# A change to a kernel

A Trainium2 kernel in Tile for eight cores. Each change is traced through the code before it is run; then its result is given, and at the end why.

## The inputs

From the reference program:

~~~python
kernel_name = 'mk_flamingo_gated_d1_seqx_r4_3920bf'
~~~

The reference program's inputs, by name, type and shape, before any split over the cores:

~~~text
x: bfloat16 [8, 100, 512]
ctx_2048: bfloat16 [8, 361, 512]
g_xattn: bfloat16 [1]
g_ffn: bfloat16 [1]
L0_xattn_Wq: bfloat16 [512, 512]
L0_xattn_bq: bfloat16 [512]
L0_xattn_Wkv: bfloat16 [512, 1024]
L0_xattn_bkv: bfloat16 [1024]
L0_xattn_Wp: bfloat16 [512, 512]
L0_xattn_bp: bfloat16 [512]
L0_ffn_Wg: bfloat16 [16, 512]
L0_ffn_W1: bfloat16 [16, 352, 512]
L0_ffn_W3: bfloat16 [16, 352, 512]
L0_ffn_W2: bfloat16 [16, 512, 352]
L0_ffn_Ws1: bfloat16 [704, 512]
L0_ffn_Ws3: bfloat16 [704, 512]
L0_ffn_Ws2: bfloat16 [512, 704]
~~~

## The kernel

This version passes the check below.

~~~python
import math
from contextlib import ExitStack
import numpy as np
import concourse.bass as bass
import concourse.tile as tile
from concourse import mybir
AF = mybir.ActivationFunctionType
ALU = mybir.AluOpType
AX = mybir.AxisListType
ET = mybir.EngineType
F32 = mybir.dt.float32
BF = mybir.dt.bfloat16
FH = mybir.dt.float16
I16 = mybir.dt.int16
ALLC = ("core_a", "core_b", "hbm")
GROUPS = [list(range(8))]
T = 100
TH = (64, 36)
NH = (512, 288)
M = 361
NK = 8 * M
NKP = 23 * 128
LN255 = math.log(255.0)
LHI = float(np.float16(LN255))
LLO = float(np.float16(LN255 - LHI))
MAGIC = 1536.0
def input_shard_spec():
    return {
        "x": (ALLC, None, None),
        "ctx_2048": (ALLC, None, None),
        "L0_ffn_W1": (ALLC, None, None),
        "L0_ffn_W3": (ALLC, None, None),
        "L0_ffn_W2": (ALLC, None, None),
        "L0_ffn_Ws1": (ALLC, None),
        "L0_ffn_Ws3": (ALLC, None),
        "L0_ffn_Ws2": (None, ALLC),
    }
class Runner:
    def __init__(self, gen, now):
        self.gen, self.ready, self.done = gen, now, False
    def run(self, now):
        while not self.done and self.ready <= now:
            try:
                self.ready = max(self.ready, now - 0.7) + next(self.gen)
            except StopIteration:
                self.done = True
    def finish(self):
        for _ in self.gen:
            pass
        self.done = True
def kernel(tc, ins, outs):
    nc = tc.nc
    ins = {k: (v if isinstance(v, bass.AP) else v[tuple(slice(None) for _ in v.shape)]) for k, v in ins.items()}
    out = outs[0][:, :, :]
    V, S, G, PE, SY = nc.vector, nc.scalar, nc.gpsimd, nc.tensor, nc.sync
    sel_np = np.zeros((8, 16, 2, 128), np.float32)
    for r in range(8):
        for e in range(2):
            sel_np[r, 2 * r + e, e, :] = 0.5
    sel_dram = nc.inline_tensor(sel_np.reshape(8, 16 * 256), "selhot")
    pid = nc.gpsimd.partition_id()
    with ExitStack() as es:
        P = es.enter_context(tc.sbuf_pool(name="persist", bufs=1))
        la_es = ExitStack()
        LA = la_es.enter_context(tc.sbuf_pool(name="loads", bufs=1))
        cin = ins["ctx_2048"].rearrange("b m c -> (b m) c")
        xin = ins["x"].rearrange("b m c -> (b m) c")
        row = lambda ap: ap.rearrange("(o n) -> o n", o=1)
        cond = LA.tile([128, 3, 512], BF, name="cond")
        SY.dma_start(out=cond[:, 0:2, :], in_=cin[0:256, :].rearrange("(t p) c -> p t c", p=128))
        nc.scalar.dma_start(out=cond[0:105, 2, :], in_=cin[256:361, :])
        xs = P.tile([T, 512], BF, name="xs")
        nc.scalar.dma_start(out=xs[:], in_=xin)
        wkv_d = ins["L0_xattn_Wkv"].rearrange("(k p) n -> p k n", p=128)
        wk = LA.tile([128, 4, 512], BF, name="wk")
        wv = LA.tile([128, 4, 512], BF, name="wv")
        wq = LA.tile([128, 4, 512], BF, name="wq")
        SY.dma_start(out=wk[:], in_=wkv_d[:, :, 0:512])
        brow = P.tile([1, 2048], BF, name="brow")
        nc.scalar.dma_start(out=brow[:, 512:1536], in_=row(ins["L0_xattn_bkv"]))
        nc.scalar.dma_start(out=brow[:, 0:512], in_=row(ins["L0_xattn_bq"]))
        SY.dma_start(out=wq[:], in_=ins["L0_xattn_Wq"].rearrange("(k p) n -> p k n", p=128))
        SY.dma_start(out=wv[:], in_=wkv_d[:, :, 512:1024])
        SY.dma_start(out=brow[:, 1536:2048], in_=row(ins["L0_xattn_bp"]))
        gt = P.tile([128, 2], BF, name="gt")
        SY.dma_start(out=gt[:, 0:1], in_=row(ins["g_xattn"]).to_broadcast((128, 1)))
        SY.dma_start(out=gt[:, 1:2], in_=row(ins["g_ffn"]).to_broadcast((128, 1)))
        wg = P.tile([16, 512], BF, name="wg")
        SY.dma_start(out=wg[:], in_=ins["L0_ffn_Wg"])
        xsb = P.tile([TH[1], 512], BF, name="xsb")
        SY.dma_start(out=xsb[:], in_=xin[TH[0]:T, :])
        wp = P.tile([128, 8, 512], BF, name="wp")
        SY.dma_start(out=wp[0:64], in_=ins["L0_xattn_Wp"].rearrange("(r p) n -> p r n", p=64))
        ws13n = P.tile([88, 2, 512], BF, name="ws13n")
        SY.dma_start(out=ws13n[:, 0, :], in_=ins["L0_ffn_Ws1"])
        SY.dma_start(out=ws13n[:, 1, :], in_=ins["L0_ffn_Ws3"])
        ws2n = P.tile([128, 4, 88], BF, name="ws2n")
        SY.dma_start(out=ws2n[:], in_=ins["L0_ffn_Ws2"].rearrange("(k p) i -> p k i", p=128))
        sel32 = P.tile([16, 256], F32, name="sel32")
        idf = LA.tile([128, 128], F32, name="idf")
        idb = P.tile([128, 128], BF, name="idb")
        idh = P.tile([128, 128], FH, name="idh")
        wrm = LA.tile([128, 512], BF, name="wrm")
        ones1 = P.tile([1, 512], BF, name="ones1")
        onesk = P.tile([128, 32], FH, name="onesk")
        epsn = P.tile([128, 1], F32, name="epsn")
        KVn = LA.tile([128, 3, 8, 2, 64], FH, name="KVn")
        Qn = LA.tile([T, 8, 2, 64], FH, name="Qn")
        tg = P.tile([128, 2], F32, name="tg")
        selh = P.tile([128, 2, 128], FH, name="selh")
        KT = P.tile([128, 8, M], FH, name="KT")
        VT = P.tile([64, 8, M], FH, name="VT")
        vam = P.tile([64, 8], F32, name="vam")
        vam4 = P.tile([128, 4], F32, name="vam4")
        QTs = P.tile([128, 8, T], FH, name="QTs")
        RK1 = P.tile([128, 2048], FH, name="RK1")
        RK2 = P.tile([128, NKP - 2048], FH, name="RK2")
        rk = lambda rows, a, b: RK1[rows, a:b] if a < 2048 else RK2[rows, a - 2048:b - 2048]
        RV = P.tile([64, NKP], FH, name="RV")
        rvm = P.tile([64, 8], F32, name="rvm")
        QT = P.tile([128, 8, T], FH, name="QT")
        QA = P.tile([128, 800], FH, name="QA")
        QN = P.tile([128, 800], FH, name="QN")
        QB = P.tile([128, 64], FH, name="QB")
        Mn = [P.tile([128, 128], FH, name=f"Mn{i}") for i in range(2)]
        Ms = P.tile([64, 128], FH, name="Ms")
        W13T = P.tile([128, 2, 2, 4, 256], BF, name="W13T")
        W13C = P.tile([128, 2, 2, 4, 128], BF, name="W13C")
        W2T = P.tile([128, 2, 3, 512], BF, name="W2T")
        WsC = P.tile([128, 4, 128], BF, name="WsC")
        Ws2T = P.tile([88, 512], BF, name="Ws2T")
        Ws2C = P.tile([128, 512], BF, name="Ws2C")
        WgT = P.tile([128, 4, 16], BF, name="WgT")
        hT = [P.tile([128, 7, NH[h]], BF, name=f"hT{h}") for h in range(2)]
        cT = LA.tile([128, 4, M], BF, name="cT")
        Vn = P.tile([128, 23, 64], FH, name="Vn")
        sv = P.tile([64, 4], F32, name="sv")
        OT = [P.tile([64, NH[h]], FH, name=f"OT{h}") for h in range(2)]
        RO = [P.tile([128, 8, TH[h]], FH, name=f"RO{h}") for h in range(2)]
        x2 = [P.tile([TH[h], 512], F32, name=f"x2{h}") for h in range(2)]
        xTn = [P.tile([128, 4, TH[h]], FH, name=f"xTn{h}") for h in range(2)]
        XA = [P.tile([128, 8, 4, TH[h]], FH, name=f"XA{h}") for h in range(2)]
        wT = [P.tile([16, TH[h]], FH, name=f"wT{h}") for h in range(2)]
        WA = [P.tile([128, 8, TH[h]], FH, name=f"WA{h}") for h in range(2)]
        wB = [P.tile([128, 2, NH[h]], FH, name=f"wB{h}") for h in range(2)]
        PARTS = (((0, 1, 2, 3),), ((0, 1), (2,), (3,)))
        mk = lambda nm, shape: [[P.tile(shape(h, len(cs)), BF, name=f"{nm}{h}{p}") for p, cs in enumerate(PARTS[h])] for h in range(2)]
        Y = mk("Y", lambda h, k: [128, 8, k, TH[h]])
        A2 = mk("A2", lambda h, k: [128, 8, k, TH[h]])
        x3 = [[P.tile([TH[h], 256], BF, name=f"x3{h}{p}") for p in range(2)] for h in range(2)]
        FN = [[P.tile([TH[h], 8, 256], BF, name=f"FN{h}{p}") for p in range(2)] for h in range(2)]
        def rstd(sp, mv, n):
            ve = sp.tile([128, 1], F32, tag="lnve", name="lnve")
            V.tensor_scalar(ve[0:n, :], mv, 1e-5, None, op0=ALU.add)
            rs = sp.tile([128, 1], F32, tag="lnrs", name="lnrs")
            G.tensor_tensor(rs[0:n, :], ve[0:n, :], epsn[0:n, :], op=ALU.pow)
            return rs
        with tc.sbuf_pool(name="wa", bufs=3) as wa, tc.psum_pool(name="pmm", bufs=4) as pmm, tc.psum_pool(name="ptr", bufs=3) as ptr, \
                tc.psum_pool(name="pwr", bufs=1) as po, tc.manual_schedule(engines={ET.PE, ET.Activation, ET.DVE, ET.Pool}):
            smt = lambda shape, dt, nm: ptr.tile(shape, dt, tag="tr", name=nm)
            mmt = lambda nm: pmm.tile([128, 512], F32, tag="mm", name=nm)
            warm = po.tile([128, 512], F32, tag="o", name="warm")
            def dummy(k):
                for _ in range(k):
                    PE.matmul(warm[:], wrm[:, 0:128], wrm[:], start=True, stop=True)
            V.memset(wrm[:], 0.0)
            V.memset(epsn[:], -0.5)
            G.memset(idf[:], 0.0)
            G.affine_select(out=idf[:], in_=idf[:], compare_op=ALU.not_equal, fill=1.0, base=0, pattern=[[-1, 128]], channel_multiplier=1)
            V.memset(KVn[:].rearrange("p t s h d -> p (t s h) d")[:, :, 32:64], 1.0)
            V.tensor_copy(idb[:], idf[:])
            V.tensor_copy(idh[:], idf[:])
            V.memset(ones1[:], 1.0)
            V.memset(onesk[:], 1.0)
            for tl in (WsC, Ws2C, selh, WA[0], WA[1]):
                V.memset(tl[:], 0.0)
            G.memset(Qn[:], 0.0)
            G.memset(RK2[:, NK - 2048:], 0.0)
            G.memset(RV[:, NK:NKP], 0.0)
            G.memset(QB[:], 0.0)
            G.memset(wp[64:128], 0.0)
            for h in range(2):
                G.memset(RO[h][64:128], 0.0)
            G.dma_start(out=sel32[:], in_=sel_dram[bass.ds(pid, 1), :].rearrange("o (p f) -> (o p) f", p=16))
            dummy(9)
            for t in range(3):
                n = 128 if t < 2 else 105
                pt = smt([128, 4, 128], BF, "ptb")
                for k in range(4):
                    PE.transpose(pt[:, k, 0:n], cond[0:n, t, k * 128:(k + 1) * 128], idb[0:n, 0:n])
                S.copy(cT[:, :, t * 128:t * 128 + n], pt[:, :, 0:n])
            dummy(5)
            st = wa.tile([T, 6], F32, name="lnst")
            V.bn_stats(st[:], xs[:])
            mv = wa.tile([T, 2], F32, name="lnmv")
            V.bn_aggr(mv[:], st[:])
            rs = rstd(wa, mv[:, 1:2], T)
            xn = wa.tile([T, 512], FH, name="xn")
            V.tensor_scalar(xn[:], xs[:], mv[:, 0:1], rs[0:T, :], op0=ALU.subtract, op1=ALU.mult)
            ks_ = [128, 128, 105]
            pk = [mmt("pk")[:] for _ in range(3)]
            pq = mmt("pq")[0:T, :]
            def k_mm(t):
                n = ks_[t]
                for k in range(4):
                    PE.matmul(pk[t][0:n, :], cT[:, k, t * 128:t * 128 + n], wk[:, k, :], start=(k == 0), stop=False)
                PE.matmul(pk[t][0:n, :], ones1[:, 0:n], brow[:, 512:1024], start=False, stop=True)
            k_mm(0)
            xT = wa.tile([128, 4, T], FH, name="xT")
            pt = smt([128, 8, 128], FH, "pt")
            for k in range(4):
                PE.transpose(pt[:, k, 0:T], xn[:, k * 128:(k + 1) * 128], idh[0:T, 0:T])
            S.copy(xT[:], pt[:, 0:4, 0:T])
            k_mm(1)
            for k in range(4):
                PE.matmul(pq, xT[:, k, :], wq[:, k, :], start=(k == 0), stop=False)
            PE.matmul(pq, ones1[:, 0:T], brow[:, 0:512], start=False, stop=True)
            qf = wa.tile([T, 512], F32, name="qf")
            S.copy(qf[:], pq)
            k_mm(2)
            qa = {}
            def q_red(i, src, n):
                am = wa.tile([128, 16], F32, tag="qam", name="qam", bufs=4)
                V.tensor_reduce(am[0:n, :], src.rearrange("p (h d) -> p h d", d=32), axis=AX.X, op=ALU.max, apply_absolute_value=True)
                qa[i] = [src, n, am]
            def q_sc(i, scale):
                src, n, am = qa[i]
                sc = wa.tile([128, 16], F32, tag="qsc", name="qsc", bufs=4)
                V.tensor_scalar(sc[0:n, :], am[0:n, :], scale / 127.0, 1e-8, op0=ALU.mult, op1=ALU.max)
                iv = wa.tile([128, 16], F32, tag="qiv", name="qiv", bufs=4)
                V.reciprocal(iv[0:n, :], sc[0:n, :])
                if scale != 1.0:
                    V.tensor_scalar(iv[0:n, :], iv[0:n, :], scale, None, op0=ALU.mult)
                qa[i] = [src, n, sc, iv]
            def q_round(i, E):
                src, n, sc, iv = qa[i]
                ti = wa.tile([128, 512], I16, tag="qti", name="qti", bufs=4)
                E.tensor_tensor(ti[0:n, :].rearrange("p (h d) -> p h d", d=32), src.rearrange("p (h d) -> p h d", d=32),
                                iv[0:n, :].unsqueeze(2).to_broadcast((n, 16, 32)), op=ALU.mult)
                qa[i].append(ti)
            def q_scale(i, E, dst):
                src, n, sc, iv, ti = qa[i]
                E.tensor_tensor(dst, ti[0:n, :].rearrange("p (h d) -> p h d", d=32), sc[0:n, :].unsqueeze(2).to_broadcast((n, 16, 32)), op=ALU.mult)
            kd = lambda t: KVn[0:ks_[t], t].rearrange("p s h d -> p (s h) d")[:, :, 0:32]
            def k_tr(t):
                n = ks_[t]
                ptk = smt([128, 8, 128], FH, "ptk")
                for s in range(8):
                    PE.transpose(ptk[:, s, 0:n], KVn[0:n, t, s].rearrange("p h d -> p (h d)"), idh[0:n, 0:n])
                S.copy(KT[:, :, t * 128:t * 128 + n], ptk[:, :, 0:n])
            def v_max(j, pv):
                V.tensor_reduce(vam4[:, j:j + 1], pv[:, 0:M], axis=AX.X, op=ALU.max, apply_absolute_value=True)
            def v_mm(j):
                pv = mmt("pv")
                for k in range(4):
                    PE.matmul(pv[:, 0:M], wv[:, k, j * 128:(j + 1) * 128], cT[:, k, :], start=(k == 0), stop=False)
                PE.matmul(pv[:, 0:M], brow[:, 1024 + 128 * j:1152 + 128 * j], ones1[:, 0:M], start=False, stop=True)
                return pv
            def v_ev(j, pv):
                for hh in range(2):
                    S.copy(VT[:, 2 * j + hh, :], pv[64 * hh:64 * hh + 64, 0:M])
            g8 = lambda ap: ap.rearrange("p (r f) -> p r f", r=8)
            with tc.collective(replica_groups=GROUPS, shared_outs=[RK1[:], RK2[:], QT[:], RV[:], rvm[:]], sems=6) as cc:
                a2a = "R P S F -> S P R F"
                q_red(0, pk[0], 128)
                q_sc(0, 1.0)
                q_round(0, V)
                q_red(1, pk[1], 128)
                q_scale(0, V, kd(0))
                k_tr(0)
                q_sc(1, 1.0)
                q_red(3, qf[:], T)
                q_sc(3, 1.0 / math.sqrt(32.0))
                q_round(3, G)
                q_round(1, V)
                q_scale(1, V, kd(1))
                q_scale(3, G, Qn[:].rearrange("p s h d -> p (s h) d")[:, :, 0:32])
                pv0 = v_mm(0)
                v_ev(0, pv0)
                k_tr(1)
                cc.remote_dma_broadcast_einops(g8(RK1[:]), KT[:, :, 0:256], remote_sem=cc.sems[1], rearrange=a2a)
                q_red(2, pk[2][0:105, :], 105)
                q_sc(2, 1.0)
                q_round(2, V)
                q_scale(2, V, kd(2))
                ptq = smt([128, 8, 128], FH, "ptq")
                for s in range(8):
                    PE.transpose(ptq[:, s, 0:T], Qn[:, s, :, :].rearrange("p h d -> p (h d)"), idh[0:T, 0:T])
                S.copy(QTs[:], ptq[:, :, 0:T])
                cc.remote_dma_broadcast_einops(QT[:], QTs[:], remote_sem=cc.sems[0], rearrange=a2a)
                pv1 = v_mm(1)
                v_ev(1, pv1)
                k_tr(2)
                cc.remote_dma_broadcast_einops(g8(RK2[:, 0:840]), KT[:, :, 256:361], remote_sem=cc.sems[4], rearrange=a2a)
                v_max(0, pv0)
                v_max(1, pv1)
                pv2 = v_mm(2)
                v_max(2, pv2)
                v_ev(2, pv2)
                cc.wait_inc(cc.sems[0], 16, acquire=[QT[:]])
                QAv, QNv = [a[:, 0:512].rearrange("p (r t) -> p r t", r=8) for a in (QA, QN)]
                V.tensor_copy(QAv[:, 0:2], QT[:, 0:2, 0:64])
                V.tensor_scalar(QNv[:, 0:2], QT[:, 0:2, 0:64], -1.0, None, op0=ALU.mult)
                pv3 = v_mm(3)
                v_max(3, pv3)
                for hh in range(2):
                    V.tensor_copy(VT[:, 6 + hh, :], pv3[64 * hh:64 * hh + 64, 0:M])
                for hh in range(2):
                    V.tensor_copy(vam[:].rearrange("p (j h) -> p h j", h=2)[:, hh, :], vam4[64 * hh:64 * hh + 64, :])
                V.tensor_copy(QAv[:, 2:8], QT[:, 2:8, 0:64])
                cc.remote_dma_broadcast_einops(g8(RV[:, 0:2048]), VT[:, :, 0:256], remote_sem=cc.sems[2], rearrange=a2a)
                cc.remote_dma_broadcast_einops(g8(RV[:, 2048:NK]), VT[:, :, 256:361], remote_sem=cc.sems[5], rearrange=a2a)
                cc.remote_dma_broadcast_einops(rvm[:].unsqueeze(2), vam[:].unsqueeze(2), remote_sem=cc.sems[3], rearrange=a2a)
                cc.wait_inc(cc.sems[1], 16, acquire=[RK1[:]])
                cc.wait_inc(cc.sems[4], 16, acquire=[RK2[:]])
                cc.wait_inc(cc.sems[2], 16, acquire=[RV[:]])
                cc.wait_inc(cc.sems[5], 16, acquire=[RV[:]])
                cc.wait_inc(cc.sems[3], 16, acquire=[rvm[:]])
            for mt in Mn + [Ms]:
                G.memset(mt[:], 0.0)
                for h in range(2):
                    rows = slice(0, 128) if mt is not Ms else slice(32 * h, 32 * h + 32)
                    G.memset(mt[rows, 64 * h + 34:64 * h + 35], LHI)
                    G.memset(mt[rows, 64 * h + 35:64 * h + 36], LLO)
        ps_es = ExitStack()
        psm = ps_es.enter_context(tc.psum_pool(name="psm", bufs=3))
        po = ps_es.enter_context(tc.psum_pool(name="po", bufs=1))
        pst = ps_es.enter_context(tc.psum_pool(name="pst", bufs=2))
        def small_weights(i):
            if i == 0:
                S.activation(tg[:], gt[:], AF.Tanh)
                G.tensor_copy(selh[0:16], sel32[:].rearrange("p (e f) -> p e f", e=2))
                return
            pw = pst.tile([128, 1024], BF, tag="st", name="pws")
            if i in (1, 2):
                wi = i - 1
                for k in range(4):
                    PE.transpose(pw[:, k * 88:(k + 1) * 88], ws13n[:, wi, k * 128:(k + 1) * 128], idb[0:88, 0:88])
                pv = pw[:, 0:352].rearrange("p (k i) -> p k i", k=4)
                for e in range(2):
                    V.tensor_copy(W13C[:, wi, e, :, 0:32], pv[:, :, 32 * e:32 * e + 32])
                V.tensor_copy(WsC[:, :, 32 * wi:32 * wi + 24], pv[:, :, 64:88])
            else:
                for k in range(4):
                    PE.transpose(pw[0:88, k * 128:(k + 1) * 128], ws2n[:, k, :], idb[:])
                V.tensor_scalar(Ws2T[:], pw[0:88, 0:512], 0.5, None, op0=ALU.mult)
                pw = pst.tile([128, 1024], BF, tag="st", name="pwg")
                for k in range(4):
                    PE.transpose(pw[:, k * 16:(k + 1) * 16], wg[:, k * 128:(k + 1) * 128], idb[0:16, 0:16])
                S.copy(WgT[:], pw[:, 0:64].rearrange("p (k i) -> p k i", k=4))
        la_es.close()
        tc.no_sync_barrier()
        for wi, nm in enumerate(("L0_ffn_W1", "L0_ffn_W3")):
            for e in range(2):
                SY.dma_start_transpose(out=W13T[:, wi, e], in_=ins[nm][e][0:256, :])
                SY.dma_start_transpose(out=W13C[:, wi, e, :, 32:128], in_=ins[nm][e][256:352, :])
        for e in range(2):
            SY.dma_start_transpose(out=W2T[:, e, 0:2, :], in_=ins["L0_ffn_W2"][e][:, 0:256])
            SY.dma_start_transpose(out=W2T[:, e, 2:3, :], in_=ins["L0_ffn_W2"][e][:, 224:352])
        es.enter_context(tc.manual_schedule(engines={ET.PE, ET.Activation, ET.DVE, ET.Pool}))
        wb = es.enter_context(tc.sbuf_pool(name="wb", bufs=2))
        shared = RO + XA + WA + A2[0] + A2[1] + FN[0] + FN[1]
        gate = {}
        def c_gen(h, cc, alloc):
            n = TH[h]
            xres = xs[0:n, :] if h == 0 else xsb[:]
            sm = cc.sems[5 * h:5 * h + 3]
            cc.remote_dma_broadcast_einops(RO[h][0:64], OT[h][:].rearrange("p (s f) -> p s f", s=8), remote_sem=sm[0], rearrange="R P S F -> S P R F")
            cc.wait_inc(sm[0], 16, acquire=[RO[h][:]])
            yield 3.7 if h == 0 else 3.8
            py = alloc([128, 512], F32)
            for r in range(8):
                c0 = 64 * (r % 2)
                PE.matmul(py[c0:c0 + n, :], RO[h][:, r, :], wp[:, r, :], start=(r < 2), stop=(r == 7), tile_position=(0, c0))
                if r == 3:
                    yield 0.6 if h == 0 else 0.6
            PE.matmul(py[0:n, :], ones1[:, 0:n], brow[:, 1536:2048], start=False, stop=True, tile_position=(0, 0))
            if h:
                yield 0.4
            V.scalar_tensor_tensor(x2[h][:], py[0:n, :], tg[0:n, 0:1], xres, op0=ALU.mult, op1=ALU.add)
            V.scalar_tensor_tensor(x2[h][:], py[64:64 + n, :], tg[64:64 + n, 0:1], x2[h][:], op0=ALU.mult, op1=ALU.add)
            st = wb.tile([128, 6], F32, tag="st6", name="st6")
            V.bn_stats(st[0:n, :], x2[h][:])
            mv = wb.tile([128, 2], F32, tag="mv2", name="mv2")
            V.bn_aggr(mv[0:n, :], st[0:n, :])
            ve = wb.tile([128, 1], F32, tag="lnve", name="lnve")
            V.tensor_scalar(ve[0:n, :], mv[0:n, 1:2], 1e-5, None, op0=ALU.add)
            if h == 0:
                yield 0.6
            rs = wb.tile([128, 1], F32, tag="lnrs", name="lnrs")
            G.tensor_tensor(rs[0:n, :], ve[0:n, :], epsn[0:n, :], op=ALU.pow)
            if h:
                nr = wb.tile([128, 1], F32, tag="lnnr", name="lnnr", bufs=1)
                G.tensor_scalar(nr[0:n, :], mv[0:n, 0:1], rs[0:n, :], -1.0, op0=ALU.mult, op1=ALU.mult)
            yield 0.6 if h == 0 else 2.6
            xn2 = wb.tile([128, 512], FH, tag="xn2", name="xn2")
            if h == 0:
                V.tensor_scalar(xn2[0:n, :], x2[h][:], mv[0:n, 0:1], rs[0:n, :], op0=ALU.subtract, op1=ALU.mult)
            else:
                S.activation(xn2[0:n, :], x2[h][:], AF.Identity, scale=rs[0:n, :], bias=nr[0:n, :])
            yield 1.7 if h == 0 else 2.0
            pt = alloc([128, 4, 128], FH)
            for k in range(4):
                PE.transpose(pt[:, k, 0:n], xn2[0:n, k * 128:(k + 1) * 128], idh[0:n, 0:n])
            S.copy(xTn[h][:], pt[:, :, 0:n])
            cc.remote_dma_broadcast_einops(XA[h][:].rearrange("p r c t -> p r (c t)"), xTn[h][:].rearrange("p c t -> p (c t)"), remote_sem=sm[1], repeat="R p f -> S p R f")
            cc.wait_inc(sm[1], 16, acquire=[XA[h][:]])
            yield 2.7 if h == 0 else 3.4
            pl = alloc([128, 16], F32)[0:n, 0:16]
            for k in range(4):
                PE.matmul(pl, xTn[h][:, k, :], WgT[:, k, :], start=(k == 0), stop=(k == 3))
            if h == 0:
                yield 0.3
            t16 = lambda nm: wb.tile([128, 16], F32, tag="g" + nm, name="g" + nm)[0:n, :]
            t1 = lambda nm: wb.tile([128, 1], F32, tag="g" + nm, name="g" + nm)[0:n, :]
            t8 = lambda nm: wb.tile([128, 8], F32, tag="g" + nm, name="g" + nm)[0:n, :]
            lm = t1("lm")
            V.tensor_reduce(lm, pl, axis=AX.X, op=ALU.max, negate=True)
            gm = t8("gm")
            V.memset(gm, -1.0)
            pe, es_ = t16("pe"), t1("es")
            S.activation(pe, pl, AF.Exp, bias=lm, accum_out=es_)
            yield 0.3 if h == 0 else 0.8
            p4 = lambda ap: ap.rearrange("p (g f) -> p g f", g=4)
            V.tensor_reduce(gm[:, 0:4], p4(pe), axis=AX.X, op=ALU.max)
            if h == 0:
                yield 0.2
            g8 = t8("g8")
            V.max(g8, gm)
            if h == 0:
                yield 0.2
            gk = wb.tile([128, 4], F32, tag="ggk", name="ggk")[0:n, :]
            V.tensor_scalar(gk, gm[:, 0:4], g8[:, 1:2], None, op0=ALU.is_ge)
            er = t1("er")
            V.reciprocal(er, es_)
            if h == 0:
                yield 0.2
            mk = t16("mk")
            V.scalar_tensor_tensor(p4(mk), p4(pe), 1.0, gk.unsqueeze(2).to_broadcast((n, 4, 4)), op0=ALU.add, op1=ALU.mult)
            pn = t16("pn")
            V.tensor_scalar(pn, pe, er, None, op0=ALU.mult)
            if h == 0:
                yield 0.2
            m8 = t8("m8")
            V.max(m8, mk)
            if h == 0:
                yield 0.2
            wt = wb.tile([128, 16], FH, tag="gwt", name="gwt")[0:n, :]
            V.scalar_tensor_tensor(wt, mk, m8[:, 3:4], pn, op0=ALU.is_ge, op1=ALU.mult)
            gate[h] = wt
            if h:
                yield 2.7
        def c_gate(h, cc, alloc):
            n = TH[h]
            sm = cc.sems[5 * h:5 * h + 3]
            wt = gate[h]
            pw = alloc([16, 128], FH)[0:16, 0:n]
            PE.transpose(pw, wt, idh[0:n, 0:n])
            S.copy(wT[h][:], pw)
            cc.remote_dma_broadcast_einops(WA[h][0:16], wT[h][:], remote_sem=sm[2], repeat="R p t -> S p R t")
            cc.wait_inc(sm[2], 16, acquire=[WA[h][:]])
            yield 4.0 if h else 1.6
            for e in range(2):
                pb = (alloc if h else alloc_b)([128, 512], F32)
                PE.matmul(pb[:, 0:NH[h]], selh[:, e, :], WA[h][:].rearrange("p r t -> p (r t)"), start=True, stop=True)
                S.copy(wB[h][:, e, :], pb[:, 0:NH[h]])
                yield 0.3
        def open_cc():
            return es.enter_context(tc.collective(replica_groups=GROUPS, shared_outs=[t[:] for t in shared], sems=15))
        def st1_gen(h, ic, alloc):
            N = NH[h]
            e, i3 = divmod(ic, 3)
            n = 24 if ic == 6 else 128
            ps = []
            for wi in range(1 if ic == 6 else 2):
                p = alloc(wi)
                for k in range(4):
                    if ic == 6:
                        w, m = WsC[:, k, :], 128
                    else:
                        w, m = (W13C[:, wi, e, k, :] if i3 == 2 else W13T[:, wi, e, k, 128 * i3:128 * i3 + 128]), 128
                    PE.matmul(p[0:m, 0:N], w, XA[h][:, :, k, :], start=(k == 0), stop=(k == 3))
                    if k % 2 == 1:
                        yield 2 * N / 1950.0
                ps.append(p)
            th = wb.tile([128, 512], FH, tag="th", name="th", bufs=3)
            S.activation(th[0:n, 0:N], ps[0][0:n, 0:N], AF.Tanh, scale=0.5)
            u = wb.tile([128, 512], F32, tag="u", name="u", bufs=3)
            V.scalar_tensor_tensor(u[0:n, 0:N], th[0:n, 0:N], 1.0, ps[0][0:n, 0:N], op0=ALU.add, op1=ALU.mult)
            if h:
                while muls:
                    mul_one()
            if ic == 6:
                V.tensor_tensor(hT[h][0:n, ic, :], ps[0][32:32 + n, 0:N], u[0:n, 0:N], op=ALU.mult)
                return
            hh = wb.tile([128, 512], BF, tag="hh", name="hh", bufs=4)
            V.tensor_tensor(hh[0:n, 0:N], ps[1][0:n, 0:N], u[0:n, 0:N], op=ALU.mult)
            muls.append((h, ic, hh))
        muls = []
        def mul_one():
            h, ic, hh = muls.pop(0)
            e, i3 = divmod(ic, 3)
            N = NH[h]
            if i3 == 2:
                (S.copy if h else V.tensor_copy)(hT[h][0:32, ic, :], hh[0:32, 0:N])
            E = G if h == 0 and ic not in order[-2:] else V
            for r0, r1 in ([(0, 128)] if i3 < 2 else [(32, 64), (64, 128)]):
                E.tensor_tensor(hT[h][r0:r1, ic, :], hh[r0:r1, 0:N], wB[h][r0:r1, e, :], op=ALU.mult)
        order = [6, 0, 1, 2, 3, 4, 5]
        chunks = [(c * 128, 128) for c in range(6)] + [(768, 32)]
        if True:
            mxs = {}
            stg = {}
            dq = []
            es_t = {}
            VQ = wb.tile([64, NKP], FH, name="VQ", bufs=1)
            ors = {}
            KOFF = (0, 512, 1024, 1536, 2048, 2468)
            def staged(c, g, h):
                return c == 0 or (c == 1 and g < 2) or (c < 6 and g in (2, 3) and h == c % 2)
            def sm_pe(t):
                c, g = divmod(t, 6)
                q0, nq = chunks[c]
                nk = 512 if g < 4 else 420
                ks = (KOFF[g], KOFF[g] + nk)
                if c < 6:
                    tl = []
                    diff = [g % 2 == 0 and staged(c, g, h) for h in range(2)]
                    if all(diff):
                        pd = pst.tile([128, 2, 512], F32, tag="st", name="pd")
                        for qq, kk, f in ((QA, ks, True), (QN, (KOFF[g + 1], KOFF[g + 1] + nk), False)):
                            for h in range(2):
                                PE.matmul(pd[:, h, 0:nk], qq[64 * h:64 * h + 64, q0:q0 + nq], rk(slice(64 * h, 64 * h + 64), *kk),
                                          start=f, stop=not f, tile_position=(64 * h, 0))
                        return pd, nk
                    for h in range(2):
                        ps = psm.tile([128, 512], F32, tag="sm", name="psm")
                        PE.matmul(ps[0:nq, 0:nk], QA[64 * h:64 * h + 64, q0:q0 + nq], rk(slice(64 * h, 64 * h + 64), *ks),
                                  start=True, stop=not diff[h], tile_position=(64 * h, 0))
                        tl.append(ps)
                    for h in range(2):
                        if diff[h]:
                            PE.matmul(tl[h][0:nq, 0:nk], QN[64 * h:64 * h + 64, q0:q0 + nq], rk(slice(64 * h, 64 * h + 64), KOFF[g + 1], KOFF[g + 1] + nk),
                                      start=False, stop=True, tile_position=(64 * h, 0))
                else:
                    ps = psm.tile([128, 512], F32, tag="sm", name="psm")
                    PE.matmul(ps[0:64, 0:nk], QB[:], rk(slice(0, 128), *ks), start=True, stop=True)
                    tl = [ps]
                return tl, nk
            def sm_dve(t, tl, nk, tick):
                c, g = divmod(t, 6)
                if g == 0:
                    mxs[c] = wb.tile([128, 2, 6], F32, tag="mx", name="mx")
                    V.memset(mxs[c][:], -3.0e38)
                mx = mxs[c]
                if c < 6 and g % 2 == 0 and staged(c, g, 0) and staged(c, g, 1):
                    tick()
                    tick()
                    return
                for h, ps in enumerate(tl):
                    n = 128 if c < 6 else 64
                    if not staged(c, g, h):
                        V.tensor_reduce(mx[0:n, h, g:g + 1], ps[0:n, 0:nk], axis=AX.X, op=ALU.max)
                    elif g % 2 == 1:
                        jk = wb.tile([128, 512], BF, tag="jk", name="jk")
                        V.tensor_tensor_reduce(jk[:, 0:nk], ps[:, 0:nk], stg.pop(h), 1.0, -3.0e38, op0=ALU.add, op1=ALU.max,
                                               accum_out=mx[:, h, g:g + 1])
                    tick()
            def sm_act(t, tl, nk):
                c, g = divmod(t, 6)
                if c < 6 and g % 2 == 0 and staged(c, g, 0) and staged(c, g, 1):
                    sg = wb.tile([128, 2, 512], F32, tag="sg", name="sg")
                    S.activation(sg[:, :, 0:nk], tl[:, :, 0:nk], AF.Relu)
                    for h in range(2):
                        stg[h] = sg[:, h, 0:nk]
                    return
                for h, ps in enumerate(tl):
                    if g % 2 == 0 and staged(c, g, h):
                        sg = wb.tile([128, 2, 512], F32, tag="sg", name="sg")
                        S.activation(sg[:, h, 0:nk], ps[:, 0:nk], AF.Relu)
                        stg[h] = sg[:, h, 0:nk]
            def nm_dve(c):
                mx = mxs.pop(c)
                nm = wb.tile([128, 2], F32, tag="nm", name="nm")
                if c < 6:
                    mt = Mn[c % 2]
                    hi = mt[:].rearrange("p (h f) -> p h f", h=2)
                    V.tensor_reduce(nm[:], mx[:], axis=AX.X, op=ALU.max, negate=True)
                    V.tensor_reduce(hi[:, :, 32], mx[:], axis=AX.X, op=ALU.max, negate=True)
                    dq.append(lambda: V.tensor_tensor(hi[:, :, 33], nm[:], hi[:, :, 32], op=ALU.subtract))
                else:
                    V.tensor_reduce(nm[0:64, 0:1], mx[0:64, 0, :], axis=AX.X, op=ALU.max, negate=True)
                    for h in range(2):
                        r = slice(32 * h, 32 * h + 32)
                        V.tensor_reduce(Ms[r, 64 * h + 32:64 * h + 33], mx[r, 0, :], axis=AX.X, op=ALU.max, negate=True)
                    for h in range(2):
                        r = slice(32 * h, 32 * h + 32)
                        V.tensor_tensor(Ms[r, 64 * h + 33:64 * h + 34], nm[r, 0:1], Ms[r, 64 * h + 32:64 * h + 33], op=ALU.subtract)
            def nm_pe(c):
                pm = psm.tile([128, 128], FH, tag="sm", name="pm")
                if c < 6:
                    PE.transpose(pm[:], Mn[c % 2][:], idh[:])
                else:
                    PE.transpose(pm[:, 0:64], Ms[:], idh[0:64, 0:64])
                return pm
            def nm_act(c, pm):
                q0, nq = chunks[c]
                for h in range(2):
                    o = 0 if c < 6 else 32 * h
                    S.copy(QA[64 * h + 32:64 * h + 64, q0:q0 + nq], pm[64 * h + 32:64 * h + 64, o:o + nq])
            groups = []
            for c in range(7):
                per = 512 // chunks[c][1]
                for k0 in range(0, 23, per):
                    groups.append((c, k0, min(per, 23 - k0)))
            def st_pe(i):
                c, k0, nk = groups[i]
                q0, nq = chunks[c]
                ps = pst.tile([128, 2, 512], F32, tag="st", name="st")
                for j in [*range(min(nk, KEEP)), *range(nk)]:
                    kt = k0 + j
                    for h in range(2):
                        PE.matmul(ps[:, h, j * nq:(j + 1) * nq], rk(slice(64 * h, 64 * h + 64), kt * 128, (kt + 1) * 128),
                                  QA[64 * h:64 * h + 64, q0:q0 + nq], start=True, stop=True, tile_position=(64 * h, 0))
                return ps
            def ex(i, ps):
                c, k0, nk = groups[i]
                w = nk * chunks[c][1]
                e = wb.tile([128, 2, 512], FH, tag="e", name="e", bufs=6)
                S.activation(e[:, :, 0:w], ps[:, :, 0:w], AF.Exp)
                eq = wb.tile([128, 2, 512], FH, tag="eq", name="eq", bufs=6)
                (V if i >= ng - 4 else G).tensor_scalar(eq[:, :, 0:w], e[:, :, 0:w], 1.0, MAGIC, op0=ALU.mult, op1=ALU.add)
                es_t[i] = (e, eq)
            def av_pe(i):
                c, k0, nk = groups[i]
                q0, nq = chunks[c]
                if k0 == 0:
                    ors[c] = po.tile([128, 512], F32, tag="o", name="o")
                o = ors[c]
                e, eq = es_t.pop(i)
                for j in range(nk):
                    kt = k0 + j
                    n = 128 if kt < 22 else 72
                    sl = slice(j * nq, (j + 1) * nq)
                    f = dict(start=(kt == 0), stop=(kt == 22))
                    for h in range(2):
                        PE.matmul(o[64 + 32 * h:96 + 32 * h, 0:nq], onesk[0:n, :], e[0:n, h, sl], tile_position=(0, 64 + 32 * h), **f)
                    for h in range(2):
                        PE.matmul(o[32 * h:32 * h + 32, 0:nq], Vn[0:n, kt, 32 * h:32 * h + 32], eq[0:n, h, sl], tile_position=(0, 32 * h), **f)
                return c if k0 + nk == 23 else None
            def norm(c):
                q0, nq = chunks[c]
                o = ors.pop(c)
                ls = wb.tile([64, 128], F32, tag="ls", name="ls")
                S.copy(ls[:, 0:nq], o[64:128, 0:nq])
                ot = wb.tile([64, 128], F32, tag="ot", name="ot")
                S.activation(ot[:, 0:nq], o[0:64, 0:nq], AF.Identity, scale=sv[:, 0:1], bias=sv[:, 2:3])
                nb = nq // 32
                tr = wb.tile([64, 128], F32, tag="tr", name="tr")
                r4 = wb.tile([64, 4], F32, tag="r4", name="r4")
                rb = wb.tile([64, 128], F32, tag="rb", name="rb")
                h = 0 if c < 4 else 1
                def p1():
                    V.transpose(tr[:, 0:nq], ls[:, 0:nq])
                def p2():
                    V.reciprocal(r4[:, 0:nb], tr[:, 0:nq].rearrange("p (b f) -> p b f", f=32)[:, :, 0])
                def p3():
                    V.transpose(rb[:, 0:nq], r4[:, 0:nb].unsqueeze(2).to_broadcast((64, nb, 32)))
                    G.tensor_tensor(OT[h][:, q0 - 512 * h:q0 - 512 * h + nq], ot[:, 0:nq], rb[:, 0:nq], op=ALU.mult)
                    if c == 3:
                        run_ca()
                if c in (5, 6):
                    for p in (p1, p2, p3):
                        p()
                else:
                    dq.extend([p1, p2, p3])
            def vprep():
                va = wb.tile([64, 1], F32, name="va", bufs=1)
                V.tensor_reduce(va[:], rvm[:], axis=AX.X, op=ALU.max)
                V.tensor_scalar(sv[:, 0:1], va[:], 1.0 / 127.0, 1e-8, op0=ALU.mult, op1=ALU.max)
                vi = wb.tile([64, 1], F32, name="vi", bufs=1)
                V.reciprocal(vi[:], sv[:, 0:1])
                for g in range(3):
                    a, b = g * 1024, min(NKP, g * 1024 + 1024)
                    G.tensor_scalar(VQ[:, a:b], RV[:, a:b], vi[:], MAGIC, op0=ALU.mult, op1=ALU.add)
            def vpe(g):
                nt = 8 if g < 2 else 7
                pt = pst.tile([128, 8, 64], FH, tag="st", name="pvt")
                for j in range(nt):
                    kt = g * 8 + j
                    PE.transpose(pt[:, j, :], VQ[:, kt * 128:(kt + 1) * 128], idh[0:64, 0:64])
                S.activation(Vn[:, g * 8:g * 8 + nt, :], pt[:, 0:nt, :], AF.Copy, bias=-MAGIC)
            vs = wb.tile([64, 4], F32, name="vs", bufs=1)
            def vsum(g):
                a, b = g * 1024, min(NK, g * 1024 + 1024)
                m = (a + b) // 2
                junk = wb.tile([64, 512], FH, tag="vj", name="vj")
                V.scalar_tensor_tensor(junk[:, 0:m - a], VQ[:, a:m], 0.0, VQ[:, m:b], op0=ALU.add, op1=ALU.add, accum_out=vs[:, g:g + 1])
            def vcol():
                V.tensor_reduce(sv[:, 1:2], vs[:, 0:3], axis=AX.X, op=ALU.add)
                V.tensor_scalar(sv[:, 1:2], sv[:, 1:2], MAGIC * NK, -MAGIC, op0=ALU.subtract, op1=ALU.mult)
                V.tensor_tensor(sv[:, 2:3], sv[:, 1:2], sv[:, 0:1], op=ALU.mult)
            G.tensor_scalar(QNv[:, 2:8], QT[:, 2:8, 0:64], -1.0, None, op0=ALU.mult)
            LAG = 8
            KEEP = 1
            NSM = 42
            STEP = 1.25
            ng = len(groups)
            pend_nm = None
            pend_norm = []
            avq = []
            def alloc_a(shape, dt):
                return psm.tile(shape, dt, tag="sm", name="ca")
            now = [0.0]
            cas = []
            def run_ca():
                cas.append(Runner(c_gen(0, cc, alloc_a), now[0]))
            def tick():
                if dq:
                    dq.pop(0)()
                now[0] += STEP / 2
                if cas:
                    cas[0].run(now[0])
            moe_ics = list(order)
            def alloc_m(wi):
                return psm.tile([128, 512], F32, tag="sm", name="hm")
            t = 0
            while t < LAG + ng or avq:
                gi = t - LAG
                now[0] = t * STEP
                if t < NSM and gi % 2 == 0:
                    tl, nk = sm_pe(t)
                ps = st_pe(gi) if 0 <= gi < ng else None
                if t < NSM and gi % 2 == 1:
                    tl, nk = sm_pe(t)
                if t < NSM:
                    sm_act(t, tl, nk)
                if 0 < t < LAG:
                    if t == 1:
                        dm = po.tile([128, 512], F32, tag="o", name="dm")
                    for i in range(1):
                        PE.matmul(dm[:], RK1[:, 0:128], RK1[:, 0:512], start=True, stop=True)
                if t < 4:
                    small_weights(t)
                if t == 2:
                    G.tensor_copy(QA[:, 512:800].rearrange("p (r t) -> p r t", r=8), QT[:, :, 64:100])
                    G.tensor_scalar(QN[:, 512:800], QA[:, 512:800], -1.0, None, op0=ALU.mult)
                    for h in range(2):
                        G.tensor_copy(QB[64 * h:64 * h + 32, 32 * h:32 * h + 32], QA[64 * h:64 * h + 32, 768:800])
                if t == 1:
                    vprep()
                if t in (4, 5, 6):
                    vpe(t - 4)
                if t in (4, 6):
                    for g in ((0,) if t == 4 else (1, 2)):
                        vsum(g)
                if t == 10:
                    vcol()
                if t > NSM and ps is not None:
                    ex(gi, ps)
                if pend_nm is not None:
                    pm = nm_pe(pend_nm)
                    nm_act(pend_nm, pm)
                    pend_nm = None
                for c in pend_norm:
                    norm(c)
                pend_norm = []
                if t == LAG + 18:
                    cc = open_cc()
                    for e in range(2):
                        V.tensor_copy(W2T[0:32, e, 2, :], Ws2T[32 * e:32 * e + 32, :])
                    V.tensor_copy(Ws2C[0:24, :], Ws2T[64:88, :])
                    for h in range(2):
                        G.memset(hT[h][:, 6, :], 0.0)
                if t <= NSM and ps is not None:
                    ex(gi, ps)
                if t == NSM:
                    dm = psm.tile([128, 512], F32, tag="sm", name="dm")
                    for i in range(2):
                        PE.matmul(dm[:], RK1[:, 0:128], RK1[:, 0:512], start=True, stop=True)
                if gi % 2 == 1 or gi >= ng:
                    k = 0
                    while avq and avq[0] <= gi - 2 and k < 2:
                        c = av_pe(avq.pop(0))
                        k += 1
                        if c is not None:
                            pend_norm.append(c)
                if ps is not None:
                    avq.append(gi)
                if t < NSM:
                    sm_dve(t, tl, nk, tick)
                    if t % 6 == 5:
                        nm_dve(t // 6)
                    if t % 6 == 0 and t > 0:
                        pend_nm = t // 6 - 1
                else:
                    tick()
                    tick()
                    if t == NSM:
                        pend_nm = 6
                if t == LAG + ng - 1:
                    cas[0].finish()
                    for _ in st1_gen(0, moe_ics.pop(0), alloc_m):
                        pass
                    g0 = st1_gen(0, moe_ics.pop(0), alloc_m)
                    for _ in range(2):
                        next(g0)
                t += 1
            for c in pend_norm:
                norm(c)
            cg = c_gate(0, cc, alloc_a)
            next(cg)
            for _ in g0:
                pass
        ps_es.close()
        pyp = es.enter_context(tc.psum_pool(name="pyp", bufs=2))
        pmi = es.enter_context(tc.psum_pool(name="pmi", bufs=2))
        ph = es.enter_context(tc.psum_pool(name="ph", bufs=2))
        def alloc_b(shape, dt):
            return pmi.tile(shape, dt, tag="mi", name="mi")
        def alloc_h(wi):
            return ph.tile([128, 512], F32, tag=f"h{wi}", name=f"h{wi}")
        def alloc_y(wi):
            return pyp.tile([128, 512], F32, tag="y", name="y")
        def st2_mm(h, p, c, ics):
            N = NH[h]
            for ic in ics:
                e, i3 = divmod(ic, 3)
                n = 128
                w = Ws2C[:, c * 128:(c + 1) * 128] if ic == 6 else W2T[0:n, e, i3, c * 128:(c + 1) * 128]
                PE.matmul(p[:, 0:N], w, hT[h][0:n, ic, :], start=(ic == order[0]), stop=(ic == order[-1]))
                yield N / 1950.0
        def st2_out(h, ps, c):
            N = NH[h]
            p = next(i for i, cs in enumerate(PARTS[h]) if c in cs)
            cs = PARTS[h][p]
            y = Y[h][p]
            S.copy(y[:, :, c - cs[0], :], ps[:, 0:N].rearrange("p (s t) -> p s t", s=8))
            if c == cs[-1]:
                sem = cc.sems[8 + 2 * p] if h else cc.sems[3]
                a = A2[h][p]
                cc.remote_dma_broadcast_einops(a[:].rearrange("p r c t -> p r (c t)"), y[:].rearrange("p s c t -> p s (c t)"), remote_sem=sem, rearrange="R P S F -> S P R F")
                cc.wait_inc(sem, 16, acquire=[a[:]])
        def st2(h):
            pa_, pb_ = [pyp.tile([128, 512], F32, tag="y", name="y") for _ in range(2)]
            yield from st2_mm(h, pa_, 0, order[:-1])
            yield from st2_mm(h, pb_, 1, order[:-1])
            pc_ = alloc_h(0)
            yield from st2_mm(h, pc_, 2, order[:-1])
            for c, p in enumerate((pa_, pb_, pc_)):
                yield from st2_mm(h, p, c, order[-1:])
                st2_out(h, p, c)
            p = alloc_h(1)
            yield from st2_mm(h, p, 3, order)
            st2_out(h, p, 3)
        def tail_gen(h):
            n = TH[h]
            x2h = x2[h]
            if h == 1:
                ps = alloc_b([128, 512], F32)
                for _ in range(2):
                    PE.matmul(ps[:], idb[:], W2T[:, 0, 0, :], start=True, stop=True)
            if h == 0:
                a = A2[0][0][:].rearrange("p r c t -> p r (c t)")
                s4 = wb.tile([128, 4, 256], F32, name="s4", bufs=1)
                s2 = wb.tile([128, 2, 256], BF, name="s2", bufs=1)
                ws = [slice(128 * p, 128 * p + 128) for p in range(2)]
                for w in ws:
                    G.tensor_tensor(s4[:, :, w], a[:, 0:4, w], a[:, 4:8, w], op=ALU.add)
                    G.tensor_tensor(s2[:, :, w], s4[:, 0:2, w], s4[:, 2:4, w], op=ALU.add)
                yield
                for p in range(2):
                    ps = alloc_b([128, 512], F32)
                    for i in range(2):
                        for r in range(2):
                            PE.matmul(ps[0:n, i * 128:(i + 1) * 128], s2[:, r, 128 * p + 64 * i:128 * p + 64 * i + 64], idb[:], start=(r == 0), stop=(r == 1))
                    w = slice(256 * p, 256 * p + 256)
                    V.scalar_tensor_tensor(x3[0][p][:], ps[0:n, 0:256], tg[0:n, 1:2], x2h[:, w], op0=ALU.mult, op1=ALU.add)
                    sem = cc.sems[(4, 14)[p]]
                    cc.remote_dma_broadcast_einops(FN[0][p][:], x3[0][p][:], remote_sem=sem, repeat="R p f -> S p R f")
                    cc.wait_inc(sem, 16, acquire=[FN[0][p][:]])
                    SY.dma_start(out=out[:, 0:n, w].rearrange("b t c -> t b c"), in_=FN[0][p][:])
                    yield
                return
            def sums(ps, p, nt):
                for i, c in enumerate(PARTS[1][p]):
                    for r in range(8):
                        c0 = 64 * (r % nt)
                        o = 128 * (c % 2)
                        PE.matmul(ps[c0:c0 + n, o:o + 128], A2[1][p][:, r, i, :], idb[:], start=(r < nt), stop=(r >= 8 - nt), tile_position=(0, c0))
            def emit(ps, p, res):
                w = slice(256 * p, 256 * p + 256)
                V.scalar_tensor_tensor(x3[1][p][:], ps[0:n, 0:256], tg[0:n, 1:2], res, op0=ALU.mult, op1=ALU.add)
                sem = cc.sems[9 + 2 * p]
                cc.remote_dma_broadcast_einops(FN[1][p][:], x3[1][p][:], remote_sem=sem, repeat="R p f -> S p R f")
                cc.wait_inc(sem, 16, acquire=[FN[1][p][:]])
                SY.dma_start(out=out[:, TH[0]:TH[0] + n, w].rearrange("b t c -> t b c"), in_=FN[1][p][:])
            ps = alloc_b([128, 512], F32)
            sums(ps, 0, 2)
            xt = wb.tile([TH[1], 256], F32, name="xt", bufs=1)
            V.scalar_tensor_tensor(xt[:], ps[64:64 + n, 0:256], tg[64:64 + n, 1:2], x2h[:, 0:256], op0=ALU.mult, op1=ALU.add)
            emit(ps, 0, xt[:])
            ps = alloc_y(0)
            sums(ps, 1, 1)
            sums(ps, 2, 1)
            emit(ps, 1, x2h[:, 256:512])
            yield
        def c_b():
            for gen in (c_gen(1, cc, alloc_b), c_gate(1, cc, alloc_b)):
                for dt in gen:
                    yield PACE * dt
        clk = 1.0
        PACE = 1.0
        cb = Runner(c_b(), 0.6)
        def adv(dt):
            nonlocal clk
            clk += dt
            cb.run(clk)
        for i, ic in enumerate(moe_ics):
            for j, dt in enumerate(st1_gen(0, ic, alloc_h)):
                adv(dt)
                if i == 0 and j == 3:
                    for _ in cg:
                        pass
            while muls:
                mul_one()
        for dt in st2(0):
            adv(dt)
        cb.finish()
        ta = tail_gen(0)
        for i, ic in enumerate(order):
            for dt in st1_gen(1, ic, alloc_y if i == 0 else alloc_h):
                pass
            if i in (1, 4, 5):
                next(ta, None)
        while muls:
            mul_one()
        for _ in ta:
            pass
        for _ in st2(1):
            pass
        for _ in tail_gen(1):
            pass
~~~

## The check

Each version is built for the chip and then run in the instruction-level simulator with its race detector on. The run must end, and the outputs must be finite and agree with the reference within bounds. A version can fail by a data race, a semaphore race, a deadlock, NaN or inf, wrong values, a read of memory that it has not written, or a refusal by the build. The simulator fills memory that was never written with NaN and refuses most reads of bytes that still belong to an earlier tile. Tile gives a tile its slot at its first write; tiles of one tag take their slots in the order in which the code first writes them, while other ready work may be reordered; a deadlock over slots is found when the kernel is built.

## Change 1, to the kernel above

~~~diff
--- before.py
+++ after.py
@@ -809,9 +809,9 @@
             for c in pend_norm:
                 norm(c)
             cg = c_gate(0, cc, alloc_a)
-            next(cg)
             for _ in g0:
                 pass
+            next(cg)
         ps_es.close()
         pyp = es.enter_context(tc.psum_pool(name="pyp", bufs=2))
         pmi = es.enter_context(tc.psum_pool(name="pmi", bufs=2))
@@ -919,7 +919,7 @@
         for i, ic in enumerate(moe_ics):
             for j, dt in enumerate(st1_gen(0, ic, alloc_h)):
                 adv(dt)
-                if i == 0 and j == 3:
+                if i == 1 and j == 1:
                     for _ in cg:
                         pass
             while muls:
~~~

### Trace

1. Hunk 1 moves `next(cg)` from before the drain of `g0` to after it. That call runs `c_gate(0, cc, alloc_a)` to its first yield: one `psm` tile (tag "sm"), a transpose on PE, `S.copy(wT[0][:], pw)`, the broadcast into `WA[0][0:16]` on `sm[2]`, and its wait. Hunk 2 moves the drain of the rest of `cg` from `i == 0 and j == 3` to `i == 1 and j == 1`. That rest makes two `alloc_b` tiles (tag "mi"), reads `selh` and `WA[0]`, and writes `wB[0][:, e, :]` for e = 0 and 1.

2. Hunk 1, slots. `psm` has bufs=3. At t = LAG+ng-1, `st1_gen` for ic 6 runs whole with one tile. Then `g0` (ic 0) takes its wi=0 tile; its two `next` calls stop at the yields after k=1 and k=3. Old order of the next tiles: ca, then hm for wi=1. New order: hm for wi=1, then ca. Does ca, which reuses an older slot, wait on something behind it? Counting back three tiles from ca gives the ic 6 tile, whose last reader is `V.tensor_tensor(hT[h][0:n, ic, :], ps[0][32:32 + n, 0:N], ...)`, written earlier and itself waiting on nothing from the gate. No slot cycle follows.

3. Hunk 1, data. `c_gate` reads `gate[0]`, set inside `c_gen(0)`, which `cas[0].finish()` ended before `g0` was made. `g0`'s remainder reads `XA[0]`, `W13T` and its own PSUM tiles, not `wB` or `WA`. It ends with `muls.append((h, ic, hh))`; with h = 0 the inner `if h: while muls` is skipped. So the swap alone reads nothing early, and leaves `muls = [(0, 0, hh)]`.

4. Hunk 1, semaphore. The broadcast on `sm[2]` = `cc.sems[2]` is issued once, with one wait of 16, after the earlier uses of `sems[0]` and `sems[1]`. The move is the same on all eight cores, so the single broadcast and single wait still pair.

5. Hunk 2, loop by hand. `order = [6, 0, 1, 2, 3, 4, 5]`; two pops leave `moe_ics = [1, 2, 3, 4, 5]`. Trip i=0 is ic=1: two values of wi, yields at k=1 and k=3, so j = 0, 1, 2, 3. Formerly `cg` was drained at j=3, before the activation of ic 1. Now nothing drains it in this trip. After the inner loop comes `while muls: mul_one()`, still inside the trip. `muls` then holds ic 0 and ic 1.

6. Who writes `wB[0]` before those calls? `mul_one` for ic=0: e=0, i3=0, `E = G` since ic is not in `order[-2:]` = [4, 5]. It issues `G.tensor_tensor(hT[0][0:128, 0, :], hh[0:128, 0:512], wB[0][0:128, 0, :])`. The only writer of `wB[0]` is `S.copy(wB[h][:, e, :], pb[:, 0:NH[h]])` in the undrained part of `c_gate(0)`. `next(cg)` stopped at `yield 4.0 if h else 1.6`, before that loop. `cb` runs only h=1 and writes `wB[1]`. No memset covers `wB`: the list of the memset loop is `WsC, Ws2C, selh, WA[0], WA[1]`, and no other memset names it.

7. Could dependency tracking repair the order? Dependences follow the order in which accesses are written; the copy comes after this read, so it gives at most a write-after-read edge, making the copy wait for the read. Both reads of `wB[0][:, 0, :]`, for ic 0 and ic 1, precede any write. The tile is in pool `persist` and is the only one made under its name, so no earlier tile of the name has filled its bytes.

8. Remaining trips. At i=1 (ic=2), j=1 the drain runs, writing both e halves; later `mul_one` calls for ic 2 to 5 read written data. The "mi" tiles of the drain go to `pmi` with bufs=2, each read at once by its `S.copy`; no cycle shows there.

9. Weighing: slots, semaphores and the swap in hunk 1 hold. The fault certain on every schedule is the GpSimd multiply of ic 0 reading `wB[0][:, 0, :]` with no prior write. It would carry NaN into `hT[0]` if let through, but the unwritten read itself is met first, whether at build or in the simulator. It is not a race, since the tracked order places the read first. Forecast: a read of never-written memory.

Verdict before the run: it reads memory that it has not written, or goes out of bounds (chance of passing: 2 in 100).

### Result

The version read memory that it had not written, or went out of bounds.

~~~text
concourse.bass_interp.WorkerFailure: Worker process crashed during simulation: 1 (exit code 1), 2 (exit code 1), 3 (exit code 1), 4 (exit code 1), 5 (exit code 1), 6 (exit code 1), 7 (exit code 1), 8 (exit code 1)
Worker 1 raised RuntimeError: Attempt to read data for sbuf tensor wB0_185 (id: 72) accessed memory that's uninitialized
(The other workers' errors are in this exception's `raised`, and on stderr.)
~~~

## Trying a fix

Steps 5 to 7 already found this fault. The message's `wB0_185` is `wB[0]`, refused on workers 1 to 8. Only the `while muls:` of trip 0 runs ahead of the moved drain, so a repair that keeps hunk 2 can hold those two products until trip 1.

~~~diff
--- before.py
+++ after.py
@@ -923,5 +923,5 @@
                     for _ in cg:
                         pass
-            while muls:
+            while i and muls:
                 mul_one()
         for dt in st2(0):
~~~

Trip 0 now leaves ic 0 and 1 queued; trip 1 fills `wB[0]` at j = 1 and then multiplies three chunks. Three live `hh` tiles fit bufs=4. The risk is tag "mi", bufs=2: a held `py` would leave the drain's two tiles one slot to share. The clock reads about 4.15 at the drain, while `cb` becomes ready for `py` at about 4.63, so that tile comes later. The margin is one step, and passing is likely. Chance of passing: 90 in 100.

The patched version was refused by the build.

~~~text
(TensorTensor: I-353)Source Kernel "test_kernel:timed_kernel"File "kernel.py",line 238 [ERROR] [NCC_EBIR028] Integer TensorTensor operation mult requires matching dtypes for all operands, got in0=float32 in1=float32 out=int16 - All operands of an integer TensorTensor operation on Pool must have the same dtype. Shift operations are the exception where in1 (shift amount) must be uint32.
~~~

### A second try, on top of the first

The build refused this version before the simulator ran, so whether the unwritten read of `wB0_185` is gone is not shown. Line 238 concerns a Pool TensorTensor mult with in0=float32, in1=float32 and out=int16. Only `q_round(3, G)` fits: it multiplies `qf` (F32) by `iv` (F32) into `ti` (I16) on `G`. The change does not touch that line. The other three calls of `q_round` name `V`. `q_scale(3, G, ...)` mixes dtypes on Pool too: int16 `ti` times float32 `sc` into the fp16 `Qn`. The message covers Pool alone, so a repair has to move both products to the Vector engine, which already runs them for chunks 0, 1 and 2. Casting in separate Pool instructions would add tiles.

~~~diff
--- before.py
+++ after.py
@@ -272,8 +272,8 @@
                 q_red(3, qf[:], T)
                 q_sc(3, 1.0 / math.sqrt(32.0))
-                q_round(3, G)
+                q_round(3, V)
                 q_round(1, V)
                 q_scale(1, V, kd(1))
-                q_scale(3, G, Qn[:].rearrange("p s h d -> p (s h) d")[:, :, 0:32])
+                q_scale(3, V, Qn[:].rearrange("p s h d -> p (s h) d")[:, :, 0:32])
                 pv0 = v_mm(0)
                 v_ev(0, pv0)
~~~

No Pool product then has an int16 operand, and the four chunks round alike. `qti` has bufs=4 for four tiles. `Qn` is still cleared by an early Pool memset that waits on nothing here, so the Vector write follows it without a cycle. The new risk is a further refusal of some Pool instruction with mixed float types, such as the `hT` product, which the message gives no sign of. That leaves a moderate doubt. Chance of passing: 80 in 100.

The patched version passed the check.

The pass confirms that the first trip's products can wait until trip 1; the patched version was not run on a chip. It cures the unwritten read and keeps both hunks. Holding the two products gives up their earlier start, and moving `q_round(3, ...)` and `q_scale(3, ...)` puts both products on the Vector engine instead of Pool. "has to move both products" says more than the message shows: its dtypes fit `q_round(3, G)` alone, and no run tested the `q_scale` move alone. "refused on workers 1 to 8" says too much: only Worker 1's line names the tensor, and the other workers show exit code 1 alone.

## Why change 1 failed

Tile follows the order in which the code writes accesses: a copy written after a read waits for that read and cannot feed it. Before the change, the drain at `i == 0 and j == 3` put both copies ahead of the first `mul_one` call of that trip.

The second refusal gives its own rule: an integer TensorTensor on Pool needs one dtype for all operands, shifts aside. The change touched no such line, and the first kernel, given as passing, has the same two Pool calls. The runs do not show why the refusal appeared only with the first patch; they show that the version with both products on the Vector engine passes.

A chip would be harmed by the first fault too (not run): by the code, `hT[0]` for ic 0 and 1 would be scaled by whatever bytes `wB[0]` held, not by the gate weights.

The trace in hindsight. The forecast was right. Step 6 decided it, finding the only writer of `wB[0]` beyond the yield where `next(cg)` stops; step 5 had placed the `mul_one` calls of trip 0 ahead of the drain. Recounted, j runs from 0 to 3 and `moe_ics` is `[1, 2, 3, 4, 5]`, as written. Step 9 left open whether the build or the simulator would stop first; the message shows simulation. Steps 2 to 4 cleared the moved `next(cg)`, and step 8 the drain's place in trip 1; the patched version keeps both and passes. Step 8 did not weigh the `py` tile that `cb` holds in the same pool; by the clock it comes one step after the drain. The trace did not foresee the Pool dtype refusal, which lies outside the changed lines.

To carry over. When the point at which a generator is drained moves across loop trips, find which writes lie past the yield where it was left suspended and check that every read of what they write comes after them, reads by queued consumers flushed at the end of earlier trips included. Tile orders accesses as the code writes them, so it cannot supply a write that is issued later.
